# A change to a kernel

A Trainium2 kernel in Tile for eight cores. Each change is traced through the code before it is run; then its result is given, and at the end why.

## The inputs

From the reference program:

~~~python
kernel_name = 'mk_decoder_preln_d1_seqx_r8_6ad89b'
~~~

The reference program's inputs, by name, type and shape, before any split over the cores:

~~~text
x: bfloat16 [16, 128, 256]
ctx_2048: bfloat16 [16, 128, 256]
L0_attn_q_a_w: bfloat16 [256, 192]
L0_attn_q_a_ln_w: bfloat16 [192]
L0_attn_q_b_w: bfloat16 [192, 6144]
L0_attn_kv_a_w: bfloat16 [256, 128]
L0_attn_kv_a_ln_w: bfloat16 [64]
L0_attn_kv_b_w: bfloat16 [64, 8192]
L0_attn_o_w: bfloat16 [4096, 256]
L0_xattn_time_decay: bfloat16 [256]
L0_xattn_time_first: bfloat16 [256]
L0_ffn_Wr: bfloat16 [256, 8]
L0_ffn_Wg: bfloat16 [8, 256, 176]
L0_ffn_Wu: bfloat16 [8, 256, 176]
L0_ffn_Wd: bfloat16 [8, 176, 256]
L0_ffn_Sg: bfloat16 [256, 704]
L0_ffn_Su: bfloat16 [256, 704]
L0_ffn_Sd: bfloat16 [704, 256]
L0_ffn_Wsg: bfloat16 [256, 1]
~~~

## The kernel

This version passes the check below.

~~~python
import numpy as np
import ml_dtypes
from concourse import mybir
import concourse.bass as bass
F32 = mybir.dt.float32
BF16 = mybir.dt.bfloat16
ACT = mybir.ActivationFunctionType
ALU = mybir.AluOpType
AX = mybir.AxisListType
GROUPS = [list(range(8))]
NEG = -1.0e30
A8 = ("core_a", "core_b", "hbm")
def input_shard_spec():
    return {
        "x": (A8, None, None),
        "ctx_2048": (A8, None, None),
        "L0_attn_q_b_w": (None, A8),
        "L0_attn_kv_b_w": (None, A8),
        "L0_attn_o_w": (A8, None),
    }
def _tables():
    t = np.arange(128, dtype=np.float64)
    inv = 1.0 / 10000.0 ** (np.arange(0, 64, 2, dtype=np.float64) / 64)
    ang = t[:, None] * inv[None, :]
    cos, sin = np.cos(ang), np.sin(ang)
    f32 = np.concatenate([np.eye(128), cos, cos, -sin, sin], axis=1).astype(np.float32)
    bf = np.concatenate([np.eye(128), np.tile(cos.T, (4, 1)), np.tile(sin.T, (4, 1))], axis=1)
    sel = np.zeros((9, 17 * 128))
    for f in range(1408):
        sel[f // 176, f] = 0.5
    sel[8, 1408:2112] = 0.5
    return f32, bf.astype(ml_dtypes.bfloat16), sel.astype(ml_dtypes.bfloat16)
def kernel(tc, ins, outs):
    nc = tc.nc
    out = outs[0]
    g = lambda n: ins["L0_" + n][tuple(slice(None) for _ in ins["L0_" + n].shape)]
    tabf_np, tabb_np, sel_np = _tables()
    tabf_d = nc.inline_tensor(tabf_np, name="tabf")
    tabb_d = nc.inline_tensor(tabb_np, name="tabb")
    sel_d = nc.inline_tensor(sel_np, name="seltab")
    with (
        tc.sbuf_pool(name="w", bufs=1) as W,
        tc.sbuf_pool(name="s1", bufs=1) as S1,
        tc.sbuf_pool(name="s2", bufs=2) as S2,
        tc.sbuf_pool(name="s3", bufs=3) as S3,
        tc.sbuf_pool(name="s4", bufs=4) as S4,
        tc.psum_pool(name="psc", bufs=4) as PSC,
        tc.psum_pool(name="ppt", bufs=1) as PPT,
        tc.psum_pool(name="ppo", bufs=1) as PPO,
        tc.psum_pool(name="pmm", bufs=2) as PMM,
    ):
        def mmt(shape, dt=F32):
            return PMM.tile(shape, dt, tag="mm", name="mm")
        def sct(shape, dt=F32):
            return PSC.tile(shape, dt, tag="sc", name="sc")
        allR = W.tile([128, 8, 2, 4, 64], BF16, name="allR")
        allL = W.tile([128, 8, 2, 4, 64], BF16, name="allL")
        allV = W.tile([128, 8, 2, 256], BF16, name="allV")
        qaT = W.tile([128, 2, 2, 128], BF16, name="qaT")
        nc.vector.memset(allR[96:128], 0.0)
        nc.gpsimd.memset(allL[96:128, 0:4], 0.0)
        nc.vector.memset(allL[96:128, 4:8], 0.0)
        nc.vector.memset(qaT[96:128], 0.0)
        mhalf = W.tile([128, 4], F32, name="mhalf")
        nc.gpsimd.memset(mhalf[:], -0.5)
        one4 = W.tile([128, 4], F32, name="one4")
        nc.gpsimd.memset(one4[:], 1.0)
        warm_ = W.tile([128, 4], F32, name="warmpow")
        nc.gpsimd.tensor_tensor(out=warm_[:], in0=one4[:], in1=mhalf[:], op=ALU.pow)
        with tc.block(schedule_with_timeline_sim=True):
            qb = W.tile([96, 2, 768], BF16, name="qb")
            kvb = W.tile([64, 4, 256], BF16, name="kvb")
            ow = W.tile([128, 4, 256], BF16, name="ow")
            tabb = W.tile([128, 384], BF16, name="tabb")
            tabf = W.tile([128, 256], F32, name="tabf")
            xs = W.tile([128, 2, 256], BF16, name="xs")
            wa = W.tile([128, 2, 320], BF16, name="wa")
            nc.sync.dma_start(out=xs[:], in_=ins["x"][:, :, :].rearrange("b t c -> t b c"))
            nc.scalar.dma_start(out=tabb[:], in_=tabb_d[:, :])
            nc.sync.dma_start(out=qb[:], in_=g("attn_q_b_w").rearrange("(k p) n -> p k n", p=96))
            nc.scalar.dma_start(out=kvb[:], in_=g("attn_kv_b_w").rearrange("r (h n) -> r h n", h=4))
            nc.sync.dma_start(out=wa[:, :, 0:192], in_=g("attn_q_a_w").rearrange("(p k) n -> p k n", k=2))
            nc.scalar.dma_start(out=wa[:, :, 192:320], in_=g("attn_kv_a_w").rearrange("(p k) n -> p k n", k=2))
            nc.scalar.dma_start(out=ow[:], in_=g("attn_o_w").rearrange("(h p) n -> p h n", p=128))
            nc.sync.dma_start(out=tabf[:], in_=tabf_d[:, :])
            qln = W.tile([96, 2], BF16, name="qln")
            nc.sync.dma_start(out=qln[:], in_=g("attn_q_a_ln_w").rearrange("(k p) -> p k", p=96), allow_slow_non_contiguous=True)
            kln = W.tile([128, 64], BF16, name="kln")
            nc.sync.dma_start(out=kln[:], in_=g("attn_kv_a_ln_w").unsqueeze(0).to_broadcast([128, 64]))
            cx = W.tile([128, 2, 256], BF16, name="cx")
            nc.sync.dma_start(out=cx[:], in_=ins["ctx_2048"][:, :, :].rearrange("b t c -> t b c"))
            tdb = W.tile([128, 2, 2], BF16, name="tdb")
            nc.sync.dma_start(out=tdb[:, 0, :], in_=g("xattn_time_decay").rearrange("(p k) -> p k", k=2))
            nc.sync.dma_start(out=tdb[:, 1, :], in_=g("xattn_time_first").rearrange("(p k) -> p k", k=2))
            wr = W.tile([128, 2, 9], BF16, name="wr")
            nc.sync.dma_start(out=wr[:, :, 0:8], in_=g("ffn_Wr").rearrange("(p k) n -> p k n", k=2), allow_slow_non_contiguous=True)
            nc.sync.dma_start(out=wr[:, :, 8:9], in_=g("ffn_Wsg").rearrange("(p k) n -> p k n", k=2), allow_slow_non_contiguous=True)
            sel = W.tile([128, 17, 128], BF16, name="sel")
            wg = W.tile([128, 2, 2176], BF16, name="wg")
            wu = W.tile([128, 2, 2176], BF16, name="wu")
            wd = W.tile([128, 17, 256], BF16, name="wd")
            def load_ffn(after):
                ds = []
                for (dst, rt, sh) in ((wg, "ffn_Wg", "ffn_Sg"), (wu, "ffn_Wu", "ffn_Su")):
                    for k in range(2):
                        ds.append(nc.sync.dma_start(
                            out=dst[:, k, 0:1408].rearrange("p (e f) -> p e f", e=8),
                            in_=g(rt).rearrange("e (p k) f -> k p e f", k=2)[k],
                        ))
                    ds.append(nc.sync.dma_start(out=dst[:, :, 1408:2112], in_=g(sh).rearrange("(p k) f -> p k f", k=2)))
                ds.append(nc.sync.dma_start(out=wd[:, 0:11, :], in_=g("ffn_Wd").rearrange("e f n -> (e f) n").rearrange("(j p) n -> p j n", p=128)))
                ds.append(nc.sync.dma_start(out=wd[:, 11:16, :], in_=g("ffn_Sd")[0:640, :].rearrange("(j p) n -> p j n", p=128)))
                ds.append(nc.sync.dma_start(out=wd[0:64, 16, :], in_=g("ffn_Sd")[640:704, :]))
                for d in ds:
                    tc.add_manual_dep(d.ins, after.ins.name, mybir.DependencyInfo(mybir.DependencyClass.Sync, mybir.DependencyReason.DATA), reason="weights after the exchange")
            identb = tabb[:, 0:128]
            cosT = tabb[:, 128:256]
            sinT = tabb[:, 256:384]
            identf = tabf[:, 0:128]
            cosK = tabf[:, 128:192]
            sinK = tabf[:, 192:256]
            def after(inst, dep):
                tc.add_manual_dep(inst.ins, dep.ins.name, mybir.DependencyInfo(mybir.DependencyClass.NoSync, mybir.DependencyReason.DATA), reason="order")
            def rsq(dst, src, eps, n, nm):
                tmp = S1.tile([128, 4], F32, name="rsqtmp" + nm)
                nc.gpsimd.tensor_scalar(out=tmp[:, 0:n], in0=src, scalar1=eps, scalar2=None, op0=ALU.add)
                return nc.gpsimd.tensor_tensor(out=dst, in0=tmp[:, 0:n], in1=mhalf[:, 0:n], op=ALU.pow)
            mvs = {nm: W.tile([128, 2], F32, name="mv_" + nm) for nm in ("x0", "x1", "f0", "f1")}
            rss = {nm: W.tile([128, 1], F32, name="rs_" + nm) for nm in ("x0", "x1", "f0", "f1")}
            def layernorm(src, dst, nm):
                st = S1.tile([128, 6], F32, name="st_" + nm)
                nc.vector.bn_stats(out=st[:], in_=src)
                mv = mvs[nm]
                nc.vector.bn_aggr(out=mv[:], in_=st[:])
                rs = rss[nm]
                rsq(rs[:], mv[:, 1:2], 1e-5, 1, nm)
                if nm[1] == "1":
                    return lambda: nc.vector.tensor_scalar(out=dst, in0=src, scalar1=mv[:, 0:1], scalar2=rs[:], op0=ALU.subtract, op1=ALU.mult)
                nmr = S1.tile([128, 1], F32, name="nmr_" + nm)
                nc.gpsimd.tensor_scalar(out=nmr[:], in0=mv[:, 0:1], scalar1=rs[:], scalar2=-1.0, op0=ALU.mult, op1=ALU.mult)
                return lambda: nc.scalar.activation(dst, src, ACT.Identity, scale=rs[:], bias=nmr[:])
            def warm(src, n):
                pw_ = PPO.tile([128, 256], F32, tag="po", name="po")
                for _ in range(n):
                    nc.tensor.matmul(pw_[:], lhsT=identb, rhs=src, start=True, stop=True)
            CK = W.tile([128, 2, 65], BF16, name="CK")
            nc.gpsimd.memset(CK[:, :, 64:65], 1.0)
            KT = W.tile([128, 2, 3, 128], BF16, name="KT")
            vT = W.tile([128, 2, 2, 128], F32, name="vT")
            qlnf = W.tile([96, 2], F32, name="qlnf")
            kd = W.tile([128, 2, 3, 2, 64], BF16, name="kdA")
            sc = W.tile([128, 2, 2], F32, name="sclA")
            ss = W.tile([128, 2, 2], F32, name="ssA")
            pqs = [None, None]
            def make_k(b):
                pq = pqs[b]
                r1 = S2.tile([128, 64], F32, name="r1")
                r2 = S2.tile([128, 64], F32, name="r2")
                rs = rsA[b][:]
                nc.vector.scalar_tensor_tensor(out=r1[:], in0=pq[:, 64:128], scalar=rs, in1=cosK, op0=ALU.mult, op1=ALU.mult)
                nc.vector.scalar_tensor_tensor(out=r2[:, 0:32], in0=pq[:, 96:128], scalar=rs, in1=sinK[:, 0:32], op0=ALU.mult, op1=ALU.mult)
                nc.vector.scalar_tensor_tensor(out=r2[:, 32:64], in0=pq[:, 64:96], scalar=rs, in1=sinK[:, 32:64], op0=ALU.mult, op1=ALU.mult)
                nc.vector.tensor_tensor(out=kd[:, b, 1, 0, :], in0=r1[:], in1=r2[:], op=ALU.add)
                nc.vector.tensor_copy(kd[:, b, 2, 0, 0:32], kd[:, b, 1, 0, 32:64])
                nc.vector.tensor_scalar(out=kd[:, b, 2, 0, 32:64], in0=kd[:, b, 1, 0, 0:32], scalar1=-1.0, scalar2=None, op0=ALU.mult)
                nc.vector.scalar_tensor_tensor(out=kd[:, b, 0, 0, :], in0=pq[:, 0:64], scalar=sc[:, b, 1:2], in1=kln[:], op0=ALU.mult, op1=ALU.mult)
                nc.vector.tensor_copy(kd[:, b, :, 1, :], kd[:, b, :, 0, :])
                cp = nc.gpsimd.tensor_copy(CK[:, b, 0:64], kd[:, b, 0, 0, :])
                pt = PPT.tile([128, 3, 128], BF16, tag="pt", name="pt")
                for j in range(3):
                    nc.tensor.transpose(pt[:, j, :], kd[:, b, j, :, :].rearrange("p a d -> p (a d)"), identb)
                return nc.vector.tensor_copy(KT[:, b, :, :], pt[:]), cp
            mineR = W.tile([96, 2, 4, 64], BF16, name="mineR")
            mineL = W.tile([96, 2, 4, 64], BF16, name="mineL")
            mineV = W.tile([128, 2, 256], BF16, name="mineV")
            qT = W.tile([128, 4, 2, 96], BF16, name="qT")
            kvT = W.tile([128, 2, 4, 64], BF16, name="kvT")
            qb4 = qb[:].rearrange("p k (h n) -> p k h n", h=4)
            xn = [W.tile([128, 256], BF16, name="xnA%d" % b) for b in range(2)]
            xnT = [W.tile([128, 2, 128], BF16, name="xnT%d" % b) for b in range(2)]
            stA = [W.tile([128, 6], F32, name="stA%d" % b) for b in range(2)]
            mvA = [W.tile([128, 2], F32, name="mvA%d" % b) for b in range(2)]
            rsA = [W.tile([128, 1], F32, name="rsA%d" % b) for b in range(2)]
            qa = [W.tile([128, 192], BF16, name="qaA%d" % b) for b in range(2)]
            def ln_stats(b):
                nc.vector.bn_stats(out=stA[b][:], in_=xs[:, b, :])
                nc.vector.bn_aggr(out=mvA[b][:], in_=stA[b][:])
            epsv = [W.tile([128, 1], F32, name="epsv%d" % b) for b in range(2)]
            kvf = W.tile([128, 128], F32, name="kvf")
            def center(b):
                nc.vector.tensor_scalar(out=xn[b][:], in0=xs[:, b, :], scalar1=mvA[b][:, 0:1], scalar2=None, op0=ALU.subtract)
            def scales(b):
                nc.gpsimd.tensor_scalar(out=epsv[b][:], in0=mvA[b][:, 1:2], scalar1=1e-6, scalar2=1e-11, op0=ALU.mult, op1=ALU.add)
                rsq(rsA[b][:], mvA[b][:, 1:2], 1e-5, 1, "A%d" % b)
            def x_transpose(b):
                pt = sct([128, 2, 128], BF16)
                for k in range(2):
                    nc.tensor.transpose(pt[:, k, :], xn[b][:, k::2], identb)
                nc.vector.tensor_copy(xnT[b][:], pt[:])
            def qkv(b):
                pq_ = sct([128, 320])
                for k in range(2):
                    nc.tensor.matmul(pq_[:], lhsT=xnT[b][:, k, :], rhs=wa[:, k, :], start=(k == 0), stop=(k == 1))
                return pq_
            def squares(b, pq_):
                junk = S2.tile([128, 192], BF16, name="junk")
                nc.scalar.activation(junk[:], pq_[:, 0:192], ACT.Square, scale=192.0 ** -0.5, accum_out=ss[:, b, 0:1])
                junk = S2.tile([128, 192], BF16, name="junk")
                nc.scalar.activation(junk[:, 0:64], pq_[:, 192:256], ACT.Square, scale=0.125, accum_out=ss[:, b, 1:2])
                rsq(sc[:, b, :], ss[:, b, :], epsv[b][:], 2, "B%d" % b)
            def q_scale(b, pq_):
                nc.scalar.activation(qa[b][:], pq_[:, 0:192], ACT.Copy, scale=sc[:, b, 0:1])
            def q_transpose(b):
                ptq = sct([96, 2, 128], BF16)
                for k in range(2):
                    nc.tensor.transpose(ptq[:, k, :], qa[b][:, 96 * k:96 * k + 96], identb)
                nc.scalar.activation(qaT[0:96, 0, b, :], ptq[:, 0, :], ACT.Copy, scale=qlnf[:, 0:1])
                return nc.vector.tensor_scalar(out=qaT[0:96, 1, b, :], in0=ptq[:, 1, :], scalar1=qlnf[:, 1:2], scalar2=None, op0=ALU.mult)
            EARLY = {mybir.EngineType.PE, mybir.EngineType.Activation, mybir.EngineType.DVE, mybir.EngineType.Pool}
            with tc.manual_schedule(engines=EARLY), tc.collective(replica_groups=GROUPS, shared_outs=[allR[0:96], allL[0:96], allV[:]], sems=3) as cc:
                sems = cc.sems
                def share(dst, src, p, sem):
                    return cc.remote_dma_broadcast_einops(
                        dst.rearrange("p r %s -> p r (%s)" % (p, p)), src[:].rearrange("p %s -> p (%s)" % (p, p)),
                        remote_sem=sem, repeat="R p f -> S p R f")
                ln_stats(0)
                nc.vector.tensor_copy(mineR[:], qb4[:, :, :, 128:192])
                center(0)
                psq = sct([128, 4, 2, 96], BF16)
                for h in range(4):
                    for k in range(2):
                        nc.tensor.transpose(psq[:, h, k, :], qb[:, k, h * 192:h * 192 + 128], identb[0:96, 0:96])
                iR = share(allR[0:96], mineR, "k h n", sems[0])
                x_transpose(0)
                scales(0)
                ln_stats(1)
                nc.vector.tensor_copy(qT[:], psq[:])
                psk = sct([128, 2, 4, 64], BF16)
                for h in range(4):
                    for v in range(2):
                        nc.tensor.transpose(psk[:, v, h, :], kvb[:, h, v * 128:v * 128 + 128], identb[0:64, 0:64])
                pq0 = qkv(0)
                nc.vector.tensor_copy(kvT[:], psk[:])
                squares(0, pq0)
                pw = mmt([96, 2, 4, 64])
                for h in range(4):
                    for k in range(2):
                        nc.tensor.matmul(pw[:, k, h, :], lhsT=qT[:, h, k, :], rhs=kvT[:, 0, h, :], start=True, stop=True)
                center(1)
                nc.vector.tensor_copy(mineL[:], pw[:])
                iL = share(allL[0:96], mineL, "k h n", sems[1])
                x_transpose(1)
                nc.vector.tensor_scalar(out=qlnf[:], in0=qln[:], scalar1=192.0 ** -0.5, scalar2=None, op0=ALU.mult)
                q_scale(0, pq0)
                pv = mmt([128, 2, 256])
                for h in range(4):
                    r0 = 64 * (h % 2)
                    nc.tensor.matmul(pv[r0:r0 + 64, h // 2, :], lhsT=kvT[:, 1, h, :], rhs=ow[:, h, :], start=True, stop=True)
                pq1 = qkv(1)
                q_transpose(0)
                nc.vector.tensor_copy(mineV[:], pv[:])
                iV = share(allV[:], mineV, "k n", sems[2])
                scales(1)
                squares(1, pq1)
                q_scale(1, pq1)
                nc.scalar.copy(kvf[:], pq1[:, 192:320])
                pqs[0] = pq0[:, 192:320]
                pqs[1] = kvf[:]
                for (dst, sem, inc) in zip((allR[0:96], allL[0:96], allV[:]), sems, (iR, iL, iV)):
                    cc.wait_inc(sem, inc, acquire=[dst])
            Qlat = W.tile([128, 2, 16, 128], BF16, name="Qlat")
            Qc = W.tile([128, 2, 16, 128], BF16, name="Qc")
            Qs = W.tile([128, 2, 16, 128], BF16, name="Qs")
            RC = W.tile([128, 2, 32], F32, name="RC")
            def proj(dst, src, b, gi):
                for i in range(4):
                    R, hp = 2 * gi + i // 2, i % 2
                    for k in range(2):
                        nc.tensor.matmul(
                            dst[:, i, :], lhsT=src[:, R, k, 2 * hp:2 * hp + 2, :].rearrange("p h n -> p (h n)"), rhs=qaT[:, k, b, :],
                            start=(k == 0), stop=(k == 1))
            def prj(b, gi):
                pX = sct([128, 4, 128])
                proj(pX, allR, b, gi)
                if gi % 2 or b:
                    src = S2.tile([128, 4, 128], BF16, name="X")
                    nc.scalar.copy(src[:], pX[:])
                else:
                    src = pX
                for (dst, tab) in ((Qc, cosT), (Qs, sinT)):
                    nc.vector.tensor_tensor(
                        out=dst[:, b, 4 * gi:4 * gi + 4, :], in0=src[:], in1=tab.unsqueeze(1).to_broadcast([128, 4, 128]), op=ALU.mult)
                pL = mmt([128, 4, 128])
                proj(pL, allL, b, gi)
                nc.scalar.copy(Qlat[:, b, 4 * gi:4 * gi + 4, :], pL[:])
            oT = W.tile([128, 2, 16, 128], BF16, name="oT")
            PTs, ons = {}, {}
            def scores(b, gi):
                sps = [sct([128, 4, 128]) for _ in range(2)]
                for j, Qx in enumerate((Qlat, Qc, Qs)):
                    for par in range(2):
                        r0 = 64 * par
                        nc.tensor.matmul(sps[par][:], lhsT=KT[r0:r0 + 64, b, j, :], rhs=Qx[r0:r0 + 64, b, 4 * gi:4 * gi + 4, :],
                                         start=(j == 0), stop=(j == 2))
                for par in range(2):
                    PT = S4.tile([128, 4, 128], BF16, name="PT")
                    nc.scalar.activation(PT[:], sps[par][:], ACT.Exp)
                    nc.gpsimd.affine_select(out=PT[:], in_=PT[:], pattern=[[0, 4], [1, 128]], base=0, channel_multiplier=-1, compare_op=ALU.is_ge, fill=0.0)
                    PTs[b, gi, par] = PT
            def pv_(b, gi):
                on = S3.tile([128, 4, 2, 64], BF16, name="on")
                ons[b, gi] = on
                for par in range(2):
                    PT = PTs[b, gi, par]
                    po = mmt([128, 4, 65])
                    for i in range(4):
                        nc.tensor.matmul(po[:, i, :], lhsT=PT[:, i, :], rhs=CK[:, b, :], start=True, stop=True)
                    rc = RC[:, b, gi * 8 + par * 4:gi * 8 + par * 4 + 4]
                    nc.vector.reciprocal(rc, po[:, :, 64])
                    nc.vector.tensor_tensor(out=on[:, :, par, :], in0=po[:, :, 0:64], in1=rc.unsqueeze(2).to_broadcast([128, 4, 64]), op=ALU.mult)
            def otr(b, gi):
                on = ons[b, gi]
                pt = PPT.tile([128, 4, 128], BF16, tag="pt", name="pt")
                for i in range(4):
                    nc.tensor.transpose(pt[:, i, :], on[:, i, :, :].rearrange("p a d -> p (a d)"), identb)
                if b == 0:
                    nc.vector.tensor_copy(oT[:, b, 4 * gi:4 * gi + 4, :], pt[:])
                else:
                    nc.scalar.copy(oT[:, b, 4 * gi:4 * gi + 4, :], pt[:])
            prj(0, 0)
            anchor_k, anchor_p = make_k(0)
            prj(0, 1)
            xn2T = W.tile([128, 2, 2, 128], BF16, name="xn2T")
            x2 = W.tile([128, 2, 256], F32, name="x2")
            CT = W.tile([128, 2, 128], BF16, name="CT")
            x1s = [W.tile([128, 256], F32, name="x1_%d" % b) for b in range(2)]
            kns = [W.tile([128, 256], F32, name="kn_%d" % b) for b in range(2)]
            Ds = [W.tile([128, 4, 2, 128], F32, name="D_%d" % b) for b in range(2)]
            nm_b = lambda b, n: n + str(b)
            scan = {n + str(b): W.tile([128, 2, 129], F32, name=n + "_%d" % b) for n in ("PP", "AA", "BB") for b in range(2)}
            def to(p, label="S"):
                while next(p) != label:
                    pass
            def post(b):
                def bnk(shape, dt=F32):
                    if b == 0:
                        return PPO.tile(shape, dt, tag="po", name="po")
                    return PPT.tile(shape, dt, tag="pt", name="pt")
                pp = bnk([128, 256])
                for pr in range(16):
                    nc.tensor.matmul(pp[:], lhsT=oT[:, b, pr, :], rhs=allV[:, pr // 2, pr % 2, :], start=(pr == 0), stop=(pr == 15))
                x1, kn, D = x1s[b], kns[b], Ds[b]
                nc.vector.tensor_tensor(out=x1[:], in0=pp[:], in1=xs[:, b, :], op=ALU.add)
                apply = layernorm(x1[:], kn[:], "x%d" % b)
                if b == 1:
                    yield "S"
                apply()
                if b == 0:
                    yield "S"
                else:
                    yield "q"
                pk = bnk([128, 2, 128])
                for k in range(2):
                    nc.tensor.transpose(pk[:, k, :], kn[:, k::2], identf)
                kT = S1.tile([128, 2, 128], F32, name="kT_%d" % b)
                nc.scalar.copy(kT[:], pk[:])
                PP = scan[nm_b(b, "PP")]
                AA = scan[nm_b(b, "AA")]
                BB = scan[nm_b(b, "BB")]
                for k in range(2):
                    nc.vector.tensor_tensor_scan(out=PP[:, k, 1:129], data0=wdec[:, k:k + 1].to_broadcast([128, 128]), data1=pk[:, k, :], initial=-1e38, op0=ALU.add, op1=ALU.max)
                Q = S1.tile([128, 2, 128], F32, name="Q_%d" % b)
                prev, cur = PP[:, :, 0:128], PP[:, :, 1:129]
                for k in range(2):
                    nc.vector.scalar_tensor_tensor(out=D[:, 0, k, :], in0=PP[:, k, 0:128], scalar=wdec[:, k:k + 1], in1=PP[:, k, 1:129], op0=ALU.add, op1=ALU.subtract)
                nc.gpsimd.tensor_tensor(out=D[:, 1], in0=kT[:], in1=cur, op=ALU.subtract)
                for k in range(2):
                    nc.vector.scalar_tensor_tensor(out=Q[:, k, :], in0=PP[:, k, 0:128], scalar=tdf[:, 1, k:k + 1], in1=kT[:, k, :], op0=ALU.subtract, op1=ALU.subtract)
                nc.vector.tensor_scalar(out=D[:, 2], in0=Q[:], scalar1=0.0, scalar2=None, op0=ALU.min)
                nc.vector.tensor_scalar(out=D[:, 3], in0=Q[:], scalar1=-1.0, scalar2=0.0, op0=ALU.mult, op1=ALU.min)
                yield "S"
                E = S1.tile([128, 4, 2, 128], F32, name="E_%d" % b)
                nc.scalar.activation(E[:, 0:2], D[:, 0:2], ACT.Exp)
                yield "e"
                nc.scalar.activation(E[:, 2:4], D[:, 2:4], ACT.Exp)
                AV = S1.tile([128, 2, 128], F32, name="AV_%d" % b)
                nc.gpsimd.tensor_tensor(out=AV[:], in0=E[:, 1], in1=vT[:, b], op=ALU.mult)
                n1 = D[:, 0]
                n2 = D[:, 1]
                d1 = D[:, 2]
                for k in range(2):
                    nc.vector.tensor_tensor_scan(out=BB[:, k, 1:129], data0=E[:, 0, k, :], data1=E[:, 1, k, :], initial=0.0, op0=ALU.mult, op1=ALU.add)
                yield "a"
                nc.gpsimd.tensor_tensor(out=n2, in0=E[:, 3], in1=vT[:, b], op=ALU.mult)
                nc.vector.tensor_tensor(out=d1, in0=E[:, 2], in1=BB[:, :, 0:128], op=ALU.mult)
                nc.vector.tensor_tensor(out=d1, in0=d1, in1=E[:, 3], op=ALU.add)
                yield "b"
                for k in range(2):
                    nc.vector.tensor_tensor_scan(out=AA[:, k, 1:129], data0=E[:, 0, k, :], data1=AV[:, k, :], initial=0.0, op0=ALU.mult, op1=ALU.add)
                nc.gpsimd.tensor_tensor(out=n1, in0=E[:, 2], in1=AA[:, :, 0:128], op=ALU.mult)
                nc.gpsimd.tensor_tensor(out=n1, in0=n1, in1=n2, op=ALU.add)
                y = D[:, 3]
                yield "m"
                for k in range(2):
                    nc.vector.reciprocal(d1[:, k], d1[:, k])
                yield "c"
                nc.vector.tensor_tensor(out=y, in0=n1, in1=d1, op=ALU.mult)
                yield "S"
                py = bnk([128, 128, 2])
                for k in range(2):
                    nc.tensor.transpose(py[:, :, k], y[:, k, :], identf)
                nc.vector.tensor_tensor(out=x2[:, b, :], in0=py.rearrange("p c k -> p (c k)"), in1=x1[:], op=ALU.add)
                xn2 = S1.tile([128, 256], F32, name="xn2_%d" % b)
                apply = layernorm(x2[:, b, :], xn2, "f%d" % b)
                yield "a"
                apply()
                yield "p"
                pt = bnk([128, 2, 128])
                for k in range(2):
                    nc.tensor.transpose(pt[:, k, :], xn2[:, k::2], identf)
                xf = S1.tile([128, 2, 128], F32, name="xf_%d" % b)
                if b == 0:
                    nc.scalar.copy(xf[:], pt[:])
                    nc.gpsimd.tensor_copy(xn2T[:, :, b, :], xf[:])
                else:
                    nc.vector.tensor_copy(xn2T[:, :, b, :], pt[:])
                    nc.scalar.copy(xf[:], pt[:])
                yield "b"
                pr_ = bnk([128, 9])
                for k in range(2):
                    nc.tensor.matmul(pr_[:], lhsT=xf[:, k, :], rhs=wrf[:, k, :], start=(k == 0), stop=(k == 1))
                lg = pr_
                m8 = S1.tile([128, 8], F32, name="m8_%d" % b)
                nc.vector.max(out=m8[:], in_=lg[:, 0:8])
                C9 = C9s[b]
                nmx = S1.tile([128, 1], F32, name="nmx_%d" % b)
                nc.vector.tensor_scalar(out=nmx[:], in0=m8[:, 0:1], scalar1=-1.0, scalar2=None, op0=ALU.mult)
                yield "c"
                ex = S1.tile([128, 8], F32, name="ex_%d" % b)
                sm = S1.tile([128, 2], F32, name="sm_%d" % b)
                nc.scalar.activation(ex[:], lg[:, 0:8], ACT.Exp, bias=nmx[:], accum_out=sm[:, 0:1])
                nc.scalar.activation(sm[:, 1:2], lg[:, 8:9], ACT.Tanh, scale=0.5)
                nc.gpsimd.tensor_scalar(out=C9[:, 8:9], in0=sm[:, 1:2], scalar1=0.5, scalar2=0.5, op0=ALU.mult, op1=ALU.add)
                yield "d"
                msk = S1.tile([128, 8], F32, name="msk_%d" % b)
                nc.vector.tensor_scalar(out=msk[:], in0=lg[:, 0:8], scalar1=m8[:, 1:2], scalar2=None, op0=ALU.is_ge)
                rcp = S1.tile([128, 1], F32, name="rcp_%d" % b)
                nc.vector.reciprocal(rcp[:], sm[:, 0:1])
                nc.vector.scalar_tensor_tensor(out=C9[:, 0:8], in0=ex[:], scalar=rcp[:], in1=msk[:], op0=ALU.mult, op1=ALU.mult)
                yield "s"
                pt = bnk([128, 128], BF16)
                nc.tensor.transpose(pt[:], C9[:], identb)
                nc.scalar.copy(CT[:, b, :], pt[:])
                yield "S"
            def exact_attention(b):
                mask = Ds[b][:, 0, 0, :]
                nc.gpsimd.memset(mask, 0.0)
                nc.gpsimd.affine_select(out=mask, in_=mask, pattern=[[-1, 128]], base=0, channel_multiplier=1, compare_op=ALU.is_ge, fill=NEG)
                def bank():
                    if b == 0:
                        return PPO.tile([128, 4, 128], BF16, tag="po", name="po")
                    return PPT.tile([128, 4, 128], BF16, tag="pt", name="pt")
                with tc.For_i(0, 16, 4) as g4:
                    on = S3.tile([128, 4, 2, 64], BF16, name="on")
                    Qg = [S3.tile([128, 4, 128], BF16, name=n) for n in ("th", "gs", "cm")]
                    for (q, Qx) in zip(Qg, (Qlat, Qc, Qs)):
                        nc.vector.tensor_copy(q[:], Qx[:, b, bass.ds(g4, 4), :])
                    for par in range(2):
                        r0 = 64 * par
                        sq = sct([128, 4, 128])
                        for i in range(4):
                            for j in range(3):
                                nc.tensor.matmul(sq[:, i, :], lhsT=Qg[j][r0:r0 + 64, i, :],
                                                 rhs=KT[r0:r0 + 64, b, j, :], start=(j == 0), stop=(j == 2))
                        sm = S1.tile([128, 4, 2, 128], F32, name="E_%d" % b).rearrange("p a c t -> p (a c t)")[:, 0:512].rearrange("p (a t) -> p a t", a=4)
                        nc.vector.tensor_tensor(out=sm, in0=sq[:], in1=mask.unsqueeze(1).to_broadcast([128, 4, 128]), op=ALU.add)
                        mx = S1.tile([128, 4], F32, name="mx")
                        nc.vector.reduce_max(out=mx[:], in_=sm, axis=AX.X)
                        nc.vector.tensor_scalar(out=mx[:], in0=mx[:], scalar1=-1.0, scalar2=None, op0=ALU.mult)
                        P = S2.tile([128, 4, 128], BF16, name="X")
                        for i in range(4):
                            nc.scalar.activation(P[:, i, :], sm[:, i, :], ACT.Exp, bias=mx[:, i:i + 1])
                        pt = bank()
                        for i in range(4):
                            nc.tensor.transpose(pt[:, i, :], P[:, i, :], identb)
                        PT = S4.tile([128, 4, 128], BF16, name="PT")
                        nc.vector.tensor_copy(PT[:], pt[:])
                        po = mmt([128, 4, 65])
                        for i in range(4):
                            nc.tensor.matmul(po[:, i, :], lhsT=PT[:, i, :], rhs=CK[:, b, :], start=True, stop=True)
                        rc = S1.tile([128, 4], F32, name="mx")
                        nc.vector.reciprocal(rc[:], po[:, :, 64])
                        nc.vector.tensor_tensor(out=on[:, :, par, :], in0=po[:, :, 0:64], in1=rc[:].unsqueeze(2).to_broadcast([128, 4, 64]), op=ALU.mult)
                    pt = bank()
                    for i in range(4):
                        nc.tensor.transpose(pt[:, i, :], on[:, i, :, :].rearrange("p a d -> p (a d)"), identb)
                    nc.vector.tensor_copy(oT[:, b, bass.ds(g4, 4), :], pt[:])
            badi = W.tile([1, 1], mybir.dt.int32, name="badi")
            def sums_unsafe():
                fc = S1.tile([128, 2, 32], F32, name="fc")
                fl = S1.tile([128, 1], F32, name="fl")
                nc.vector.tensor_scalar(out=fc[:], in0=RC[:], scalar1=1e-20, scalar2=1e20, op0=ALU.max, op1=ALU.min)
                nc.vector.tensor_tensor(out=fc[:], in0=fc[:], in1=RC[:], op=ALU.not_equal)
                nc.vector.tensor_reduce(out=fl[:], in_=fc[:], axis=AX.XY, op=ALU.max)
                pf = mmt([1, 1])
                nc.tensor.matmul(pf[:], lhsT=fl[:], rhs=one4[:, 0:1], start=True, stop=True)
                nc.vector.tensor_copy(badi[:], pf[:])
            def redo_if(done):
                bad = nc.values_load(badi[0:1, 0:1], min_val=0, max_val=128)
                with tc.If(bad > 0):
                    for b in range(2):
                        exact_attention(b)
                        p = post(b)
                        for _ in range(done[b]):
                            to(p)
            hT = W.tile([128, 17, 2, 128], BF16, name="hT")
            fin = W.tile([128, 2, 256], BF16, name="fin")
            allO = [W.tile([128, 8, 256], BF16, name="allO%d" % b) for b in range(2)]
            class FFN:
                def __init__(self, b):
                    self.b, self.t, self.pd = b, {}, None
                def a(self, g):
                    b, m = self.b, min(4, 17 - 4 * g)
                    pg, pu = sct([128, 4, 128]), sct([128, 4, 128])
                    for (dst, w_) in ((pg, wg), (pu, wu)):
                        for i in range(m):
                            j = 4 * g + i
                            for k in range(2):
                                nc.tensor.matmul(dst[:, i, :], lhsT=w_[:, k, 128 * j:128 * j + 128], rhs=xn2T[:, k, b, :], start=(k == 0), stop=(k == 1))
                    th = S3.tile([128, 4, 128], BF16, name="th")
                    nc.scalar.activation(th[:, 0:m], pg[:, 0:m], ACT.Tanh, scale=0.5)
                    gs = S3.tile([128, 4, 128], BF16, name="gs")
                    nc.scalar.copy(gs[:, 0:m], pg[:, 0:m])
                    self.t[g] = dict(m=m, pu=pu, th=th, gs=gs)
                def c(self, g):
                    t = self.t[g]
                    m = t["m"]
                    t["gu"] = gu = S3.tile([128, 4, 128], BF16, name="gu")
                    nc.vector.scalar_tensor_tensor(out=gu[:, 0:m], in0=t["th"][:, 0:m], scalar=1.0, in1=t["pu"][:, 0:m], op0=ALU.add, op1=ALU.mult)
                    if self.b:
                        t["gc"] = gc = S3.tile([128, 4, 128], BF16, name="gc")
                        nc.vector.tensor_tensor(out=gc[:, 0:m], in0=t["gs"][:, 0:m], in1=gu[:, 0:m], op=ALU.mult)
                def q(self, g):
                    t = self.t[g]
                    m = t["m"]
                    pc = mmt([128, 4, 128])
                    for i in range(m):
                        nc.tensor.matmul(pc[:, i, :], lhsT=sel[:, 4 * g + i, :], rhs=CT[:, self.b, :], start=True, stop=True)
                    t["cm"] = cm = S3.tile([128, 4, 128], BF16, name="cm")
                    nc.scalar.copy(cm[:, 0:m], pc[:, 0:m])
                    if not self.b:
                        t["gc"] = gc = S3.tile([128, 4, 128], BF16, name="gc")
                        nc.gpsimd.tensor_tensor(out=gc[:, 0:m], in0=t["gs"][:, 0:m], in1=cm[:, 0:m], op=ALU.mult)
                def h(self, g):
                    t = self.t[g]
                    m = t["m"]
                    nc.vector.tensor_tensor(out=hT[:, 4 * g:4 * g + m, self.b, :], in0=t["gc"][:, 0:m], in1=t["cm" if self.b else "gu"][:, 0:m], op=ALU.mult)
                def d(self, g):
                    if self.pd is None:
                        self.pd = (PPT.tile([128, 256], F32, tag="pt", name="pt") if self.b else PPO.tile([128, 256], F32, tag="po", name="po"))
                    for j in range(4 * g, 4 * g + self.t[g]["m"]):
                        nc.tensor.matmul(self.pd[:], lhsT=hT[:, j, self.b, :], rhs=wd[:, j, :], start=(j == 0), stop=(j == 16))
                    if g == 4:
                        nc.vector.tensor_tensor(out=fin[:, self.b, :], in0=self.pd[:], in1=x2[:, self.b, :], op=ALU.add)
            def send(b):
                with tc.collective(replica_groups=GROUPS, shared_outs=[allO[b][:]], sems=1) as cc:
                    (so,) = cc.sems
                    io = cc.remote_dma_broadcast_einops(allO[b][:], fin[:, b, :], remote_sem=so, repeat="R p f -> S p R f")
                    cc.wait_inc(so, io, acquire=[allO[b][:]])
                nc.sync.dma_start(out=out[:, :, :].rearrange("(r b) t c -> b t r c", r=8)[b], in_=allO[b][:])
            def att(b, s):
                if s < 4:
                    scores(b, s)
                if s < 2:
                    prj(b, s + 2)
                if 0 <= s - 1 < 4:
                    pv_(b, s - 1)
                if 0 <= s - 2:
                    otr(b, s - 2)
            p0, p1 = post(0), post(1)
            att(0, 0)
            att(0, 1)
            q_transpose(1)
            anchor_k, anchor_p = make_k(1)
            load_ffn(anchor_k)
            att(0, 2)
            att(0, 3)
            att(0, 4)
            att(0, 5)
            pt = sct([128, 2, 2, 128], BF16)
            for b in range(2):
                for k in range(2):
                    nc.tensor.transpose(pt[:, b, k, :], cx[:, b, k::2], identb)
            nc.scalar.copy(vT[:], pt[:])
            after(nc.gpsimd.memset(sel[:], 0.0), anchor_p)
            nc.scalar.dma_start(out=sel[0:9], in_=sel_d[:, :].rearrange("e (j f) -> e j f", j=17))
            after(nc.gpsimd.memset(wg[:, :, 2112:2176], 0.0), anchor_p)
            after(nc.gpsimd.memset(wu[:, :, 2112:2176], 0.0), anchor_p)
            after(nc.gpsimd.memset(wd[64:128, 16, :], 0.0), anchor_p)
            tdf = W.tile([128, 2, 2], F32, name="tdf")
            after(nc.vector.tensor_copy(tdf[:], tdb[:]), anchor_k)
            wrf = W.tile([128, 2, 9], F32, name="wrf")
            after(nc.vector.tensor_copy(wrf[:], wr[:]), anchor_k)
            wdec = W.tile([128, 2], F32, name="wdec")
            nc.scalar.activation(wdec[:], tdf[:, 0, :], ACT.Exp)
            nc.vector.tensor_scalar(out=wdec[:], in0=wdec[:], scalar1=-1.0, scalar2=None, op0=ALU.mult)
            C9s = [W.tile([128, 128], BF16, name="C9_%d" % b) for b in range(2)]
            for b in range(2):
                after(nc.gpsimd.memset(C9s[b][:], 0.0), anchor_p)
                for (n, v) in (("PP", -1e38), ("AA", 0.0), ("BB", 0.0)):
                    after(nc.gpsimd.memset(scan[nm_b(b, n)][:, :, 0:1], v), anchor_p)
            to(p0)
            prj(1, 0)
            prj(1, 1)
            att(1, 0)
            att(1, 1)
            att(1, 2)
            att(1, 3)
            att(1, 4)
            att(1, 5)
            to(p0)
            sums_unsafe()
            to(p1)
            to(p0)
            redo_if((3, 1))
            def warm(n):
                pw_ = mmt([128, 512])
                for _ in range(n):
                    nc.tensor.matmul(pw_[:], lhsT=identb, rhs=wg[:, 0, 0:512], start=True, stop=True)
            f0, f1 = FFN(0), FFN(1)
            with tc.manual_schedule(engines=EARLY):
                to(p1, "q")
                to(p0, "a")
                to(p1, "S")
                warm(6)
                to(p0, "p")
                to(p1, "e")
                to(p0, "b")
                to(p1, "a")
                to(p0, "c")
                to(p0, "d")
                f0.a(0)
                to(p1, "b")
                to(p0, "s")
                to(p0, "S")
                f0.a(1)
                to(p1, "m")
                f0.c(0)
                to(p1, "c")
                f0.q(0)
                f0.a(2)
                to(p1, "S")
                f0.c(1)
                to(p1, "a")
                f0.q(1)
                f0.a(3)
                f0.h(0)
                to(p1, "p")
                f0.c(2)
                to(p1, "b")
                f0.d(0)
                f0.c(3)
                to(p1, "c")
                f0.q(2)
                f0.a(4)
                f0.h(1)
                to(p1, "d")
                to(p1, "s")
                f0.q(3)
                f1.a(0)
                f0.d(1)
                to(p1, "S")
                f0.h(2)
                f0.c(4)
                f0.q(4)
                f0.d(2)
                f1.q(0)
                f1.a(1)
                f0.h(3)
                f1.c(0)
                f0.d(3)
                f0.h(4)
                f1.h(0)
                f0.d(4)
                send(0)
                f1.q(1)
                f1.c(1)
                f1.a(2)
                f1.d(0)
                f1.h(1)
                f1.q(2)
                f1.c(2)
                f1.a(3)
                f1.d(1)
                f1.h(2)
                f1.q(3)
                f1.c(3)
                f1.a(4)
                f1.d(2)
                f1.h(3)
                f1.q(4)
                f1.c(4)
                f1.d(3)
                f1.h(4)
                f1.d(4)
                send(1)
~~~

## The check

Each version is built for the chip and then run in the instruction-level simulator with its race detector on. The run must end, and the outputs must be finite and agree with the reference within bounds. A version can fail by a data race, a semaphore race, a deadlock, NaN or inf, wrong values, a read of memory that it has not written, or a refusal by the build. The simulator fills memory that was never written with NaN and refuses most reads of bytes that still belong to an earlier tile. Tile gives a tile its slot at its first write; tiles of one tag take their slots in the order in which the code first writes them, while other ready work may be reordered; a deadlock over slots is found when the kernel is built. The race detector takes semaphore waits and drains, with what follows from them, as order. Queue order serves between TensorE's matmuls and transposes, except in the row-tile case below; on another engine it does not order a compute instruction's write after an earlier compute instruction's read, whatever the distance. It also counts as data races, when nothing orders them, two engines on one PSUM bank and 32-partition quadrant, reads included; two matmuls from different row tiles of one tiling mode into one bank and quadrant; and two Pool instructions in which different Q7 cores both read or both write the same 16 partitions, the cores being counted from each operand's start partition. A wait on an engine's compute instruction covers its earlier compute instructions. Most reads of SBUF or PSUM bytes last written under another tensor's name are refused, padding included.

## Change 1, to the kernel above

~~~diff
--- before.py
+++ after.py
@@ -423,8 +423,8 @@
                     nc.scalar.copy(xf[:], pt[:])
                     nc.gpsimd.tensor_copy(xn2T[:, :, b, :], xf[:])
                 else:
+                    nc.scalar.copy(xf[:], pt[:])
                     nc.vector.tensor_copy(xn2T[:, :, b, :], pt[:])
-                    nc.scalar.copy(xf[:], pt[:])
                 yield "b"
                 pr_ = bnk([128, 9])
                 for k in range(2):
@@ -537,9 +537,11 @@
                     m = t["m"]
                     t["gu"] = gu = S3.tile([128, 4, 128], BF16, name="gu")
                     nc.vector.scalar_tensor_tensor(out=gu[:, 0:m], in0=t["th"][:, 0:m], scalar=1.0, in1=t["pu"][:, 0:m], op0=ALU.add, op1=ALU.mult)
-                    if self.b:
-                        t["gc"] = gc = S3.tile([128, 4, 128], BF16, name="gc")
-                        nc.vector.tensor_tensor(out=gc[:, 0:m], in0=t["gs"][:, 0:m], in1=gu[:, 0:m], op=ALU.mult)
+                def g(self, g):
+                    t = self.t[g]
+                    m = t["m"]
+                    t["gc"] = gc = S3.tile([128, 4, 128], BF16, name="gc")
+                    nc.vector.tensor_tensor(out=gc[:, 0:m], in0=t["gs"][:, 0:m], in1=t["gu"][:, 0:m], op=ALU.mult)
                 def q(self, g):
                     t = self.t[g]
                     m = t["m"]
@@ -640,6 +642,7 @@
                 to(p0, "c")
                 to(p0, "d")
                 f0.a(0)
+                warm(2)
                 to(p1, "b")
                 to(p0, "s")
                 to(p0, "S")
@@ -654,53 +657,59 @@
                 to(p1, "a")
                 f0.q(1)
                 f0.a(3)
+                warm(5)
                 f0.h(0)
                 to(p1, "p")
                 f0.c(2)
                 to(p1, "b")
                 f0.d(0)
+                f0.a(4)
                 f0.c(3)
                 to(p1, "c")
                 f0.q(2)
-                f0.a(4)
+                f1.a(0)
                 f0.h(1)
                 to(p1, "d")
+                f0.c(4)
                 to(p1, "s")
                 f0.q(3)
-                f1.a(0)
+                f1.c(0)
+                f1.a(1)
                 f0.d(1)
                 to(p1, "S")
                 f0.h(2)
-                f0.c(4)
                 f0.q(4)
                 f0.d(2)
                 f1.q(0)
-                f1.a(1)
+                f1.g(0)
+                f1.c(1)
                 f0.h(3)
-                f1.c(0)
                 f0.d(3)
                 f0.h(4)
+                f0.d(4)
                 f1.h(0)
-                f0.d(4)
                 send(0)
                 f1.q(1)
-                f1.c(1)
                 f1.a(2)
+                f1.g(1)
                 f1.d(0)
+                f1.c(2)
                 f1.h(1)
                 f1.q(2)
-                f1.c(2)
                 f1.a(3)
+                f1.g(2)
                 f1.d(1)
+                f1.c(3)
+                f1.q(3)
                 f1.h(2)
-                f1.q(3)
-                f1.c(3)
                 f1.a(4)
                 f1.d(2)
-                f1.h(3)
                 f1.q(4)
                 f1.c(4)
+                f1.g(3)
+                f1.g(4)
+                f1.h(3)
+                f1.h(4)
                 f1.d(3)
-                f1.h(4)
                 f1.d(4)
                 send(1)
~~~

### Trace

**Step 1. The hunks in order.**
- `post`, b == 1: `nc.scalar.copy(xf[:], pt[:])` now precedes `nc.vector.tensor_copy(xn2T[:, :, b, :], pt[:])`. Both read one "pt" PSUM bank.
- `FFN.c` loses its b == 1 branch. A new method `g` makes `gc` (S3 tag "gc") from `gs` and `t["gu"]`.
- `warm(2)` is added after `f0.a(0)`: PSUM tag "mm", reads `wg`.
- The long hunk adds `warm(5)`. It moves `f0.a(4)`, `f1.a(0)`, `f1.a(1)` (tags "sc", "th", "gs") and `f0.c(4)`, `f1.c(0)` through `f1.c(3)` (tag "gu") earlier, places `f1.g(0..4)`, moves `f0.d(4)` before `f1.h(0)`, and regroups the last h and d calls.

**Step 2. The swap in `post`.** Does it put ACT and DVE on one bank at once? The PSUM page of the Trainium skill counts two reading engines on one bank and quadrant as a collision. Both reads name the same Tile tile `pt`, and Tile serializes any same-bank pair of two engines within a tensor. Before the change the order was DVE then ACT; now it is ACT then DVE. The next `bnk` tile, `pr_`, waits for both reads, and both are written earlier. `xf` feeds the router matmul under `yield "b"`, later in program order. Closed.

**Step 3. The split `c`/`g`.** Is every name written before it is read? `g` reads `t["gs"]` from `a`, and `t["gu"]` from `c`.
- The calls run `f1.c(0)`, later `f1.g(0)`; `f1.c(1)`, later `f1.g(1)`; and so on to `f1.c(4)`, `f1.g(3)`, `f1.g(4)`.
- `f1.h(0)` follows `f1.g(0)`, `f1.h(1)` follows `f1.g(1)`, `f1.h(2)` follows `f1.g(2)`, and `f1.h(3)`, `f1.h(4)` come after both last g calls.
- For FFN(0), `gc` still comes from `q`, and no `f0.g` is called.
- The parameter `g` hides only the outer lambda, which the method does not use.
- Operands are BF16 in SBUF on VectorE, `[128, m, 128]`, as before.

Names and shapes are in order.

**Step 4. The rule for slots here.** The block runs under `with tc.manual_schedule(engines=EARLY)`, where EARLY holds PE, Activation, DVE and Pool. Those queues therefore keep the written order. A tile that takes a slot must find a slot of its tag whose earlier occupant's last use is already written ahead of it, or at least does not wait for this tile's first write, whether behind it on the same queue or through other engines. Each tag is now counted.

**Step 5. Tag "sc", 4 slots.** Each `a` takes two, `pg` (freed by its two ACT reads) and `pu` (freed by `c`). So an `a` needs the `c` of the `a` two before it.
- `f0.a(2)`: `f0.c(0)` is earlier.
- `f0.a(4)`: `f0.c(2)` is earlier.
- `f1.a(0)`: `f0.c(3)` is earlier.
- `f1.a(1)`: `f0.c(4)` sits after `to(p1, "d")`, earlier.
- `f1.a(2)`: `f1.c(0)` is earlier.
- `f1.a(4)`: `f1.c(2)` is earlier.

No cycle over "sc".

**Step 6. Tags "th" and "gs", 3 slots.** "th" is freed by `c` at a lag of three, a looser need than step 5. "gs" is freed by `f0.q` or `f1.g`.
- `f0.a(3)` needs `f0.q(0)`, `f0.a(4)` needs `f0.q(1)`: both earlier.
- `f1.a(0)` needs `f0.q(2)`, the line directly before it.
- `f1.a(1)` needs `f0.q(3)`, two lines before.
- `f1.a(2)` needs `f0.q(4)`, earlier.
- `f1.a(3)` needs `f1.g(0)` and `f1.a(4)` needs `f1.g(1)`, both earlier.

These counts hold.

**Step 7. Tag "gu", 3 slots.** The tile is `t["gu"] = gu = S3.tile([128, 4, 128], BF16, name="gu")`, and S3 has `bufs=3`. Both FFN objects go through this line, so they share the tag. Its reader for b == 0 is `h`, through `t["cm" if self.b else "gu"]`; for b == 1 it is now `g`. By hand, in order of first write:
- `f0.c(0)`, `f0.c(1)`, `f0.c(2)` fill the three slots. `f0.h(0)` is written before `f0.c(2)`, so gu0 is free by then or shortly after.
- `f0.c(3)` needs gu0 gone: `f0.h(0)` is earlier. Live: gu1, gu2, gu3.
- `f0.h(1)` comes next and frees gu1.
- `f0.c(4)`, after `to(p1, "d")`, takes gu1's slot. Live: gu2, gu3, gu4.
- Then `to(p1, "s")`, `f0.q(3)`, and `f1.c(0)`, which wants a fourth tile.

Is any of gu2, gu3, gu4 released before `f1.c(0)`? Their only readers are `f0.h(2)`, `f0.h(3)` and `f0.h(4)`. The printed order is `f1.c(0)`, `f1.a(1)`, `f0.d(1)`, `to(p1, "S")`, `f0.h(2)`. So none is.

Could `f0.h(2)` run ahead? It is `nc.vector.tensor_tensor`, and `f1.c(0)` is `nc.vector.scalar_tensor_tensor`. Both are on DVE, which is in EARLY, so the written order stands; the skill's VectorE queue is strict FIFO too. `f1.c(0)` waits for a slot that only a later instruction on its own queue frees. That is a cycle.

In the version before the change, `f0.c(4)` followed `f0.h(2)` and `f1.c(0)` followed `f0.h(3)`, so at most three gu tiles were live, which agrees with the count.

**Step 8. Does free-slot choice alter step 7?** With any choice of slot, three live tiles fill three slots, and the tags of other names do not lend slots. The tiles of an earlier use of "gu" play no part: `exact_attention` allocates "th", "gs" and "cm" from S3, not "gu". The finding stands.

**Step 9. The remaining places.**
- "gc": `f0.q(3)` needs `f0.h(0)`, `f0.q(4)` needs `f0.h(1)`, `f1.g(0)` needs `f0.h(2)`, `f1.g(1)` needs `f0.h(3)`, `f1.g(2)` needs `f0.h(4)`, `f1.g(3)` needs `f1.h(0)`, `f1.g(4)` needs `f1.h(1)`; all are earlier.
- "cm": `f1.q(3)` needs `f1.h(0)` and `f1.q(4)` needs `f1.h(1)`; both are earlier.
- "mm": the added `warm` tiles have no reader, and each `pc` is freed by the ACT copy in its own `q`.
- `f0.d(4)` before `f1.h(0)`: `hT` groups for b = 0 are complete after `f0.h(4)`, and `send(0)` follows the write of `fin`.
- `f1.a(0)` reads `xn2T` b = 1, written in p1 before label "b", which is earlier. `f1.q(0)` reads `CT` b = 1, written before p1's last "S", also earlier.

**Step 10. Weighing.** The one fault is the fourth live "gu" tile at `f1.c(0)`, with its release, `f0.h(2)`, behind it on the same DVE queue. It holds on every schedule that respects the manual order, and a deadlock over slots is found when the kernel is built, before any value is computed. Everything else traced closes. The forecast is a deadlock.

Verdict before the run: it deadlocks (chance of passing: 3 in 100).

### Result

The version deadlocked.

~~~text
concourse.bass_interp.DeadlockException: Deadlock detected!
Tile gu_1560 (needed by I-1561, InstTensorScalarPtr from kernel.py::539) is waiting for a slot of tag 'gu' (without tag= or offset=, a tile's tag is its name) of pool 's3' (bufs=3); all of that tag's slots are held by gu_1475, gu_1498, gu_1544.
If the tiles on a line above must be live at the same time, raise bufs= for their tag or give some of them another tag.
Core 0, ins I-1591, InstTensorTensor from kernel.py::559 deadlocked waiting for instruction I-1561, InstTensorScalarPtr from kernel.py::539 to start in instruction I-1591
Core 0, ins I-1598, InstMatmult from kernel.py::564 deadlocked waiting for instruction I-1591, InstTensorTensor from kernel.py::559 to complete in instruction I-1598
Core 0, ins I-1599, InstMatmult from kernel.py::564 deadlocked waiting for instruction I-1591, InstTensorTensor from kernel.py::559 to complete in instruction I-1599
Core 0, ins I-1599, InstMatmult from kernel.py::564 deadlocked waiting for instruction I-1598, InstMatmult from kernel.py::564 to start in instruction I-1599
Core 0, ins I-1600, InstMatmult from kernel.py::564 deadlocked waiting for instruction I-1599, InstMatmult from kernel.py::564 to start in instruction I-1600
Core 0, ins I-1603, InstMatmult from kernel.py::550 deadlocked waiting for instruction I-1601, InstMatmult from kernel.py::564 to start in instruction I-1603
Core 0, ins I-1604, InstMatmult from kernel.py::550 deadlocked waiting for instruct
~~~

## Trying a fix

Step 7 found this: gu_1560 is the `f1.c(0)` tile, written by I-1561; gu_1475, gu_1498 and gu_1544 belong to `f0.c(2)` through `f0.c(4)`; I-1591 is the releasing `f0.h(2)`. The repair moves only `f1.c(0)` behind it.

~~~diff
--- before.py
+++ after.py
@@ -674,9 +674,9 @@
                 to(p1, "s")
                 f0.q(3)
-                f1.c(0)
                 f1.a(1)
                 f0.d(1)
                 to(p1, "S")
                 f0.h(2)
+                f1.c(0)
                 f0.q(4)
                 f0.d(2)
~~~

`f0.h(2)` now frees a "gu" slot before `f1.c(0)`. `f1.c(1)` reuses the slot that `f1.g(0)` frees while `f0.h(3)` and `f0.h(4)` are pending; that rests on free slots being taken in any order. At `f1.a(1)` one "sc" slot is still held by the pu of `f1.a(0)`, so two of four fit. `f1.a(2)` follows both c calls. The remaining risk is a hidden fault elsewhere in the new order. Chance of passing: 88 in 100.

The patched version passed the check.

The run confirms that moving `f1.c(0)` behind `f0.h(2)` is enough for the check; the patched version was not run on a chip. No slot is added. It also bears out reusing the slot that `f1.g(0)` frees while two older "gu" tiles stay live. It gives up part of the hoist of `f1.c(0)`, which still precedes `f0.h(3)`. No other printed place needs mending.

## Why change 1 failed

The rule comes from the message, read with the written order: a first write must not find every slot of its tag held when the release itself waits for that write, here because it comes later on the same queue. The tag "gu" has three slots, shared by both FFN objects. Before the change `f0.c(4)` came after `f0.h(2)` and `f1.c(0)` after `f0.h(3)`, so at most three tiles were live.

On a chip. The build stops while the instructions are being ordered, so no program exists and nothing reaches a chip.

The trace in hindsight. Step 5 overstates a need. Step 7 decided the case, and its count of at most three live tiles before the change also holds.

Steps 5, 6 and 9 recount without a second shortage, also in the patched version. Step 5 asks for more than four slots require: `pg` is freed by the two ACT reads inside its own `a`, so the `c` of the `a` three before it is enough, the one that "th" needs in step 6. The stricter test passes, so both findings stand.

Step 4 rested on reading `manual_schedule` as keeping the written order, whose definition is not printed; the message bears that out for this pair. Steps 2 and 3 were not settled by the failing run. The patched version keeps both the swap in `post` and the split of `c` and `g`, and it passed, which agrees with them.

To carry over. When calls that allocate are hoisted in a manually ordered section, list each tag's first writes and last reads in the new order across all objects that share the tag, and check that no first write finds all `bufs` tiles live with every release that could free one waiting for that write, whether behind it on its own queue or through other engines.
